# A change to a kernel

A Trainium2 kernel in raw Bass. Each change is traced through the code before it is run; then its result is given, and at the end why.

## The kernel

This version passes the check below. Parts that the changes do not touch are left out, as marked.

~~~python
from contextlib import ExitStack
import concourse.bass as bass
from concourse import mybir
F32 = mybir.dt.float32
FR = mybir.dt.float32r
BF16 = mybir.dt.bfloat16
F16 = mybir.dt.float16
I32 = mybir.dt.int32
U32 = mybir.dt.uint32
ALU = mybir.AluOpType
ACT = mybir.ActivationFunctionType
AX = mybir.AxisListType
# ... lines 13 to 20 left out
def flamingo(nc, x, ctx, ctxT, gates, wqT, wkT, wvT, woT, bq, bk, bv, bo, router_w, router_b,
             w13, w2e, w1T, conv_w, conv_b, w2T, out):
    B, C, D = ctx.shape
# ... lines 24 to 27 left out
    TB = S // P
# ... lines 29 to 32 left out
    E = router_w.shape[2]
# ... lines 34 to 53 left out
    with ExitStack() as top:
# ... lines 55 to 59 left out
        gate = keep("gate", [P, 2, NT], F32)
# ... lines 61 to 86 left out
        n.TB = TB
# ... lines 88 to 95 left out
        n.gate = gate
# ... lines 97 to 130 left out
def attention(nc, n):
    B, C, D, S, KD, NT, TB, HD, H, HG, NG, E = n.B, n.C, n.D, n.S, n.KD, n.NT, n.TB, n.HD, n.H, n.HG, n.NG, n.E
# ... lines 133 to 136 left out
    with ExitStack() as ctx:
        def sb(name, shape, dt, c=ctx):
            return c.enter_context(nc.sbuf_tensor(name, shape, dt))
        def sem(name, c=ctx):
            return c.enter_context(nc.semaphore(name))
# ... lines 142 to 153 left out
        with ExitStack() as c1:
# ... lines 155 to 199 left out
            def _(act):
                for s, h, (q, v) in zip(srcs, his, loaded):
                    act.wait_ge(q, v)
                    act.activation(h, s, ACT.Copy).then_inc(hi_done, 1)
# ... lines 204 to 206 left out
            def _(dve):
# ... lines 208 to 215 left out
                for half_b in range(2):
                    for m in range(NG):
                        dve.wait_ge(kv_full, use + 1)
                        bs = slice(half_b * B // 2, (half_b + 1) * B // 2)
                        dve.tensor_scalar(kc[:, bs, m, :],
                                          kv_ps[use % 4][:, 0:B // 2 * C].rearrange("p (b c) -> p b c", c=C),
                                          bk_s[:, m:m + 1], None, ALU.add).then_inc(kv_free, 1)
                        use += 1
                for b in range(B):
                    dve.wait_ge(kv_full, use + 1)
                    dve.tensor_tensor(vc[:, b], kv_ps[use % 4][0:C, :], bv_s[:], ALU.add).then_inc(kv_free, 1)
# ... lines 227 to 230 left out
                dve.tensor_scalar(bo_t[:], bo_s[:], tg[:, 0:1], None, ALU.mult)
# ... lines 232 to 368 left out
        def _(pool):
            def rstd(mv_sem, count, mv, ve, rs, out_sem, tmp_count):
                pool.wait_ge(mv_sem, count)
                pool.tensor_tensor(ve[:], mv[:, :, 1], eps[:], ALU.add).then_inc(rs_tmp, 1)
                pool.wait_ge(rs_tmp, tmp_count)
                pool.tensor_tensor(rs[:], ve[:], half[:], ALU.pow).then_inc(out_sem, 1)
            def run(s, b, mid, back, front, par=None):
# ... lines 376 to 379 left out
                if back:
                    pool.wait_ge(xres_in, s * 16)
                    for j in range(2):
                        pool.tensor_tensor(xres[:, j], xres[:, j], bo_t[:], ALU.add).then_inc(xb_done, 1)
# ... lines 384 to 389 left out
            def normalise(s, j):
                pool.wait_ge(ri_done, s * 2 + j + 1)
                pool.tensor_tensor(prob[:, j], prob[:, j], ri[:, j].unsqueeze(2).to_broadcast([P, H, C]),
                                   ALU.mult).then_inc(p_done, 1)
            whole(pool, run)
        @block.scalar
        def _(act):
            def hi(full, count, done, dst, src):
                act.wait_ge(full, count)
                act.activation(dst, src, ACT.Copy).then_inc(done, 1)
            def run(s, b, mid, back, front, par=None):
# ... lines 401 to 403 left out
                def keys(b):
                    for i in range(HG):
                        q = slice(i * HD, (i + 1) * HD)
                        act.activation(kbd[q, 0, :, i * C:(i + 1) * C], kc_heads(q, b),
                                       ACT.Copy).then_inc(bd_hi, 1)
                def tcopy(u, dst, done, parts=P):
                    i = t[u]
                    act.wait_ge(t_full, tb + i + 1)
                    act.activation(dst, t_ps[0:parts, i % 2].rearrange("p (a b) -> p a b", b=P), ACT.Copy).then_inc(done, 1)
                def exps(j):
                    for pair in range(2):
                        act.wait_ge(s_sub, s * 4 + 2 * j + pair + 1)
                        g = slice(pair * H // 2, (pair + 1) * H // 2)
                        act.activation(prob[:, j, g], prob[:, j, g], ACT.Exp, scale=n.SCALE).then_inc(e_done, 1)
                if mid:
                    exps(0)
                if back:
                    for i, u in enumerate(("o0", "o1")):
                        act.wait_ge(m_full, mb + m[u] + 1)
                        act.activation(oT[:, 0, 2 * i:2 * i + 2], m_ps[:, m[u] % 2].rearrange("p (a b) -> p a b", b=W2),
                                       ACT.Copy).then_inc(m_hi, 1)
                if mid and par == 0:
                    act.activation(vb[:], vc[:, ds(b, 1), :].rearrange("c o d -> c (o d)"), ACT.Copy).then_inc(v_done, 1)
# ... lines 427 to 447 left out
        def _(dve):
            def run(s, b, mid, back, front, par=None):
# ... lines 450 to 467 left out
                def softmax_in(j):
                    for pair in range(2):
# ... lines 470 to 473 left out
                        dve.tensor_reduce(mxp, sc, AX.X, ALU.max).then_inc(mx_done, 1)
# ... lines 475 to 477 left out
                def softmax_sum(j):
                    dve.wait_ge(e_done, s * 4 + 2 * j + 2)
                    dve.tensor_reduce(sm[:, j], prob[:, j], AX.X, ALU.add).then_inc(sum_done, 1)
# ... lines 481 to 496 left out
                if front:
                    dve.wait_ge(rs1_done, s + 2)
                    for j in range(2):
                        dve.tensor_scalar(xn[:, j], xin[:, j], mv1[:, j, 0:1], rs1[:, j:j + 1], ALU.subtract,
                                          ALU.mult).then_inc(xn_done, 1)
# ... lines 502 to 512 left out
                if back:
# ... lines 514 to 516 left out
                    for j in range(2):
                        u = f"w{j}"
                        dve.wait_ge(m_full, mb + m[u] + 1)
                        dve.scalar_tensor_tensor(out=x1[:, j], in0=m_ps[:, m[u] % 2], scalar=tg[:, 0:1], in1=xres[:, j],
                                                 op0=ALU.mult, op1=ALU.add).then_inc(m_free, 1)
# ... lines 522 to 529 left out
                if back:
# ... lines 531 to 533 left out
                    for j in range(2):
                        dve.tensor_scalar(xn2[:, j], x1[:, j], mv2[:, j, 0:1], rs2[:, j:j + 1], ALU.subtract,
                                          ALU.mult).then_inc(xn2_done, 1)
                for i in range(2):
                    if front:
                        u = f"q{i}"
                        for g in range(2):
                            dve.wait_ge(m_hi, hb + (2 if back else 0) + 2 * i + 2)
                            ins = dve.scalar_tensor_tensor(
                                out=qT[:, 1 - par, 1, 2 * i + g], in0=m_ps[:, m[u] % 2, g * W2:(g + 1) * W2],
                                scalar=bq_s[:, 2 * i + g:2 * i + g + 1], in1=qT[:, 1 - par, 0, 2 * i + g].bitcast(F32),
                                op0=ALU.add, op1=ALU.subtract)
                        ins.then_inc(m_free, 1)
# ... lines 547 to 551 left out
                if back:
                    for j in range(2):
                        u = f"r{j}"
                        dve.wait_ge(m_full, mb + m[u] + 1)
                        dve.tensor_tensor(logits[:, ds((s - 1) * 2 + j, 1), :].rearrange("p o e -> p (o e)"),
                                          m_ps[:, m[u] % 2, 0:E], rb[:], ALU.add).then_inc(m_free, 1)
# ... lines 558 to 664 left out
def experts(nc, n):
    NT, E, KD, D, KH, HID, NSH, NE = n.NT, n.E, n.KD, n.D, n.KH, n.HID, n.NSH, n.NE
    MT, MAXT, DH = n.MIN_TILES, n.MAXT, n.DH
    ident, logits, gate, slot, tg, mean = n.ident, n.logits, n.gate, n.slot, n.tg, n.mean
# ... lines 669 to 676 left out
    with ExitStack() as ctx:
        def sb(name, shape, dt):
            return ctx.enter_context(nc.sbuf_tensor("e_" + name, shape, dt))
        def sem(name):
            return ctx.enter_context(nc.semaphore("e_" + name))
# ... lines 682 to 690 left out
        before = sb("before", [P, P], BF16)
# ... lines 692 to 868 left out
        def _(act):
            act.wait_ge(dif_done, 1)
            act.activation(ex[:], dif[:], ACT.Exp).then_inc(ex_done, 1)
            def shared(t, last=False):
# ... lines 873 to 878 left out
                act.activation(hT[:, 0], h_ps[:], ACT.Copy).then_inc(h_hi, 1)
# ... lines 880 to 890 left out
            def routed(r, lead, last):
# ... lines 892 to 899 left out
                act.activation(hT[:, 0, 0:KH], h_ps[:, 0:KH], ACT.Copy).then_inc(h_hi, 1)
            def x_high(g):
                act.wait_ge(x_full, g + 1)
                act.activation(xeT[:, 0], x_ps[:], ACT.Copy).then_inc(x_hi, 1)
            def y_copy(r):
# ... lines 905 to 907 left out
                act.activation(ye[:], y_ps[:], ACT.Copy).then_inc(y_copied, 1)
# ... lines 909 to 932 left out
            for e in range(NSH):
                act.wait_ge(ws_in[e], 32)
                act.activation(w[:, e, 0], wraw[:, e], ACT.Copy).then_inc(ws_hi, 1)
# ... lines 936 to 964 left out
        def _(dve):
            steps = [0]
            def then(ins):
                steps[0] += 1
                ins.then_inc(route, 1)
                dve.wait_ge(route, steps[0])
            for t in range(NT):
                ins = dve.max(top8[:, t], logits[:, t])
            then(ins)
            for t in range(NT):
                ins = dve.max_index(idx8[:, t], top8[:, t], logits[:, t])
            then(ins)
# ... lines 977 to 979 left out
            for s in range(2):
                ins = dve.tensor_tensor(hot[:, s], idx[:, s].unsqueeze(2).to_broadcast([P, NT, E]),
                                        iota_e[:].unsqueeze(1).to_broadcast([P, NT, E]), ALU.is_equal)
            then(ins)
            dve.tensor_tensor(chosen[:], hot[:, 0], hot[:, 1], ALU.add).then_inc(chosen_done, 1)
            dve.wait_ge(counted, 1)
            then(dve.tensor_copy(tot[:], r_ps[:, 1].rearrange("p (t e) -> p e t", e=E)))
            for e in range(E):
                ins = dve.tensor_tensor_scan(cum[:, e], onesf[:], tot[:, e], 0.0, ALU.mult, ALU.add)
            then(ins)
            then(dve.tensor_tensor(big[:], cum[:, :, NT - 1:NT].to_broadcast([P, E, NT]),
                                   iota_t[:].unsqueeze(1).to_broadcast([P, E, NT]), ALU.is_gt))
            then(dve.tensor_reduce(tiles[:], big[:], AX.X, ALU.add))
            then(dve.tensor_scalar(tiles[:], tiles[:], float(MT), None, ALU.max))
            then(dve.tensor_tensor_scan(tcum[:], onesf[:, 0:E], tiles[:], 0.0, ALU.mult, ALU.add))
# ... lines 995 to 998 left out
            then(dve.scalar_tensor_tensor(out=base[:], in0=first[:, 0:E].unsqueeze(2).to_broadcast([P, E, NT]),
                                          scalar=float(P), in1=base[:], op0=ALU.mult, op1=ALU.add))
            then(dve.tensor_tensor(pos[:], r_ps[:, 0].rearrange("p (t e) -> p t e", e=E),
                                   base[:].rearrange("p e t -> p t e"), ALU.add))
            for s in range(2):
                ins = dve.tensor_tensor(sel[:, s], hot[:, s], pos[:], ALU.mult)
            then(ins)
            then(dve.tensor_reduce(posf[:], sel[:], AX.X, ALU.add))
            dve.tensor_copy(slot[:], posf[:]).then_inc(slot_done, 1)
            dve.wait_ge(ex_done, 1)
            then(dve.tensor_scalar(den[:], ex[:], 1.0, None, ALU.add))
            then(dve.reciprocal(den[:], den[:]))
            then(dve.tensor_scalar(gate[:, 0], den[:], tg[:, 2:3], None, ALU.mult))
            then(dve.tensor_tensor(gate[:, 1], gate[:, 0], ex[:], ALU.mult))
# ... lines 1013 to 1015 left out
            def shared(t, lead=True, last=False):
                for i in range(NSH):
                    dve.wait_ge(sg_done, t * NSH + i + 1)
                    dve.tensor_tensor(hh[:, i], u_ps[:, i, HID:2 * HID], sg[:, i], ALU.mult).then_inc(hh_done, 1)
# ... lines 1020 to 1028 left out
            def add_shared(t):
# ... lines 1030 to 1033 left out
                dve.scalar_tensor_tensor(out=x2[:], in0=y_ps[:], scalar=tg[:, 2:3], in1=xr[:], op0=ALU.mult,
                                         op1=ALU.add).then_inc(x2_done, 1)
            def routed(r, last):
                g = r + NT
                dve.wait_ge(sg_done, g + NT * (NSH - 1) + 1)
                dve.tensor_tensor(hh[:, 0], u_ps[:, 0, HID:2 * HID], sg[:, 0], ALU.mult).then_inc(hh_done, 1)
# ... lines 1040 to 1044 left out
            def quantise(c):
# ... lines 1046 to 1048 left out
                dve.tensor_scalar(raw, raw, inv[:, i:i + 1], MAGIC, ALU.mult, ALU.add).then_inc(fq_steps, 1)
# ... lines 1050 to 1063 left out
            dve.tensor_reduce(inv[:], s_ps[:, 0:2 * NC].rearrange("p (i c) -> p i c", c=NC), AX.X, ALU.add).then_inc(mean_steps, 1)
            dve.wait_ge(mean_steps, 1)
            dve.tensor_scalar(mean[:], inv[:], 1.0 / (D * DH), EPS_Q, ALU.mult, ALU.max).then_inc(mean_steps, 1)
# ... lines 1067 to 1156 left out
                pe.wait_ge(w_ready, q + 1)
                if q == 0:
                    routed(0, ring)
                    routed(1, ring, ring)
                    pe.wait_ge(bounds_done, 1)
                    first_tile = 2
                else:
                    first_tile = bound(pe, q)
                    routed(first_tile, ring, (ring - 1) % WB)
                    first_tile = first_tile + 1
                end = bound(pe, q + 1)
                final = q == E - 1
                with pe.Fori(first_tile, end - 1 if final else end) as r:
                    routed(r, ring, ring)
                if final:
                    routed(end - 1, ring, ring, True)
                    pe.wait_ge(y_copied, end - 1)
                    down(end + (NT - 1), (ring,))
def tail(nc, n):
    B, C, S, D, KD, TB, DH, KF = n.B, n.C, n.S, n.D, n.KD, n.TB, n.DH, n.KF
    ident, tg, gate, slot = n.ident, n.tg, n.gate, n.slot
    RING = 4
    HB = 2
    XB = 4
    OFFSET = 1536.0
    ROUND = MAGIC + float(0x6600)
    with ExitStack() as ctx:
        def sb(name, shape, dt=F32):
            return ctx.enter_context(nc.sbuf_tensor("t_" + name, shape, dt))
        def sem(name):
            return ctx.enter_context(nc.semaphore("t_" + name))
        def psum(name, shape):
            return ctx.enter_context(nc.psum_tensor("t_" + name, shape, F32))
        w1q = sb("w1q", [P, KD, DH], FR)
        w2q = sb("w2q", [P, KF, D], BF16)
        cwr = sb("cwr", [P, KF, 3])
        cw = sb("cw", [P, KF, 3])
        cb = sb("cb", [P, KF])
        g2 = sb("g2", [P, 1])
        wsum = sb("wsum", [P, D], BF16)
        lift = sb("lift", [P, P], BF16)
        half = sb("half", [P, TB])
        eps = sb("eps", [P, TB])
        X = sb("x", [P, XB, TB, D])
        y = sb("y", [P, 4, D])
        craw = sb("craw", [C, 2, D])
        ctraw = sb("ctraw", [P, 2, KD, C])
        xw = sb("xw", [P, TB, D])
        xT = sb("xT", [P, TB, KD, P])
        pr = sb("pr", [P, TB, C])
        prT = sb("prT", [C, TB, P])
        st = sb("st", [P, 2, TB, 6])
        mv = sb("mv", [P, 2, TB, 2])
        ve = sb("ve", [P, 2, TB])
        rs = sb("rs", [P, 2, TB])
        nmr = sb("nmr", [P, 2, TB])
        nm = sb("nm", [P, TB])
        su = sb("su", [P, TB])
        ri = sb("ri", [P, TB])
        rt = sb("rt", [P, TB])
        ax = sb("ax", [P, TB])
        axi = sb("axi", [P, TB])
        sc = sb("sc", [P, TB])
        dq = sb("dq", [P, TB])
        xdT = sb("xdT", [P, 2, KD, TB, P], FR)
        h = sb("h", [P, HB, KF // 2, S, 2])
        am = sb("am", [P, 2, S])
        srow = sb("srow", [P, S])
        mx = sb("mx", [P, TB])
        mxc = sb("mxc", [P, TB])
        mi = sb("mi", [P, TB])
        s2 = sb("s2", [P, TB])
        d2 = sb("d2", [P, 2, TB])
        f_ps = psum("f_ps", [P, RING, 512])
        o_ps = psum("o_ps", [P, 2, D])
        q_ps = psum("q_ps", [P, 2, TB, P])
        x2_in = [sem(f"x2_in{i}") for i in range(XB)]
        y_in = [sem("y_in0"), sem("y_in1")]
        ctx_in = [sem("ctx_in0"), sem("ctx_in1")]
        cw_in = sem("cw_in")
# ... lines 1237 to 1243 stand in the diff
        mv1_done = sem("mv1_done")
        mv2_done = sem("mv2_done")
        rstd_steps = sem("rstd_steps")
        nmr1_done = sem("nmr1_done")
        nmr2_done = sem("nmr2_done")
        xn_done = sem("xn_done")
        xt_full = sem("xt_full")
        xt_copied = sem("xt_copied")
        s_full = sem("s_full")
        nm_done = sem("nm_done")
        e_done = sem("e_done")
        p_full = sem("p_full")
        p_copied = sem("p_copied")
        ri_done = sem("ri_done")
        rt_done = sem("rt_done")
        o_full = sem("o_full")
        x3_done = sem("x3_done")
        x4_done = sem("x4_done")
        ax_steps = sem("ax_steps")
        sc_done = sem("sc_done")
        q_done = sem("q_done")
        xd_done = sem("xd_done")
        xdt_full = sem("xdt_full")
        xdt_hi = sem("xdt_hi")
        xdt_lo = sem("xdt_lo")
        wsum_steps = sem("wsum_steps")
        f_full = sem("f_full")
        mid_tap = sem("mid_tap")
        prev_tap = sem("prev_tap")
        conv_done = sem("conv_done")
        h_done = sem("h_done")
        max_done = sem("max_done")
        amt_full = sem("amt_full")
        scale_steps = sem("scale_steps")
        row_full = sem("row_full")
        row_done = sem("row_done")
        u_done = sem("u_done")
        hq_done = sem("hq_done")
        y_full = sem("y_full")
        y_done = sem("y_done")
        out_done = sem("out_done")
        assert KF == 16 and TB == RING == XB and B >= 4
        def whole(run):
            for s in range(-2, B + 2):
                run(s, 0 <= s - 2, 0 <= s - 1 < B, 0 <= s < B, 0 <= s + 1 < B, s + 2 < B)
        f_uses, o_uses = [], []
        for s in range(-2, B + 2):
            if 2 <= s <= B:
                o_uses += [("y", s - 2, j) for j in range(TB)]
            if 0 <= s + 1 < B:
                f_uses += [("x", s + 1, j) for j in range(TB)]
                o_uses += [("o", s + 1, j) for j in range(TB)]
            if 0 <= s < B:
                f_uses += [("f", s, m) for m in range(KF)]
            if 0 <= s + 1 < B:
                f_uses += [("d", s + 1, j) for j in range(TB)]
        f_at = {u: i for i, u in enumerate(f_uses)}
        o_at = {u: i for i, u in enumerate(o_uses)}
        def f_bank(*use):
            return f_ps[:, f_at[use] % RING]
        def f_tiles(*use):
            return f_bank(*use).rearrange("p (k t) -> p k t", t=P)
        def o_bank(*use):
            return o_ps[:, o_at[use] % 2]
        def last_reader(kind, b, j):
            if kind == "f":
                return conv_done, b * KF + j + 1
            return {"x": xt_copied, "d": xdt_lo, "y": y_done, "o": x3_done}[kind], b * TB + j + 1
        halves = h[:].bitcast(F16)
        def tile(b, m):
            return h[:, b % HB, m // 2, :, m % 2]
        def rounded(b, k, j):
            return halves[:, b % HB, k // 2, j * P:(j + 1) * P, 2 * (k % 2)]
        lifts = {0: (3,), 1: (4,), 2: (5,), 3: (6,), 4: (7,), 5: (8,), 6: (9,), 12: (10,), 13: (11,), 14: (12,), 15: (13, 14, 15)}
        block = ctx.enter_context(nc.Block())
        @block.sync
        def _(sp):
            def load(b):
                sp.dma_start(X[:, b % XB], n.tile_rows(n.x2_d, b * TB, TB)).then_inc(x2_in[b % XB], 16)
            def load_ctx(b):
                sp.dma_start(craw[:, b % 2], n.ctx[b]).then_inc(ctx_in[b % 2], 16)
                sp.dma_start(ctraw[:, b % 2], n.ctxT[:, :, b * C:(b + 1) * C]).then_inc(ctx_in[b % 2], 16)
            def run(s, down, quant, up, cross, comb_next):
                if down:
                    sp.wait_ge(y_done, (s - 1) * TB)
                    sp.dma_start(n.tile_rows(n.out, (s - 2) * TB, TB), X[:, (s - 2) % XB]).then_inc(out_done, 16)
                if comb_next:
                    if s + 2 >= XB:
                        sp.wait_ge(out_done, (s - 1) * 16)
                    load(s + 2)
                    if s >= 0:
                        sp.wait_ge(o_full, (s + 1) * TB)
                    load_ctx(s + 2)
                if s == -2:
                    sp.dma_start(cwr[:], n.conv_w).then_inc(cw_in, 16)
                    sp.dma_start(cb[:], n.conv_b).then_inc(cw_in, 16)
                    sp.dma_start(w2q[:].rearrange("p k f -> p (k f)"), n.w2q_d[:, :]).then_inc(w2_in, 16)
            whole(run)
            sp.wait_ge(out_done, B * 16)
        @block.gpsimd
        def _(pool):
            rstds = [0]
            def gather(b, j):
                for i in range(2):
# ... lines 1348 to 1361 stand in the diff
            def rstd(which, mv_sem, b, done):
                pool.wait_ge(mv_sem, (b + 1) * TB)
                pool.tensor_tensor(ve[:, which], mv[:, which, :, 1], eps[:], ALU.add).then_inc(rstd_steps, 1)
                pool.wait_ge(rstd_steps, rstds[0] + 1)
                pool.tensor_tensor(rs[:, which], ve[:, which], half[:], ALU.pow).then_inc(rstd_steps, 1)
                pool.wait_ge(rstd_steps, rstds[0] + 2)
                pool.tensor_tensor(ve[:, which], mv[:, which, :, 0], rs[:, which], ALU.mult).then_inc(rstd_steps, 1)
                pool.wait_ge(rstd_steps, rstds[0] + 3)
                pool.tensor_scalar(nmr[:, which], ve[:, which], -1.0, None, ALU.mult).then_inc(done, 1)
                rstds[0] += 3
            def column_sums():
                part = h[:, 1, 0:2].rearrange("p a t w -> p (a t w)").bitcast(BF16).rearrange("p (e d) -> p e d", d=D)
                pool.wait_ge(w2_in, 16)
                pool.tensor_tensor(part[:, 0:8], w2q[:, 0:8], w2q[:, 8:16], ALU.add).then_inc(wsum_steps, 1)
                pool.wait_ge(wsum_steps, 1)
                pool.tensor_tensor(part[:, 0:4], part[:, 0:4], part[:, 4:8], ALU.add).then_inc(wsum_steps, 1)
                pool.wait_ge(wsum_steps, 2)
                pool.tensor_tensor(part[:, 0:2], part[:, 0:2], part[:, 2:4], ALU.add).then_inc(wsum_steps, 1)
                pool.wait_ge(wsum_steps, 3)
                pool.tensor_tensor(wsum[:], part[:, 0], part[:, 1], ALU.add).then_inc(wsum_steps, 1)
            def run(s, down, quant, up, cross, comb_next):
                def products(first, last):
                    for m in range(first, last):
                        ht = tile(s - 1, m)
                        pool.tensor_tensor(ht, ht, srow[:], ALU.mult).then_inc(u_done, 1)
                if s == 0:
                    column_sums()
                if quant and up:
# ... lines 1390 to 1417 stand in the diff
            whole(run)
        @block.scalar
        def _(act):
            def run(s, down, quant, up, cross, comb_next):
                def silu(m):
                    act.wait_ge(conv_done, s * KF + m + 1)
                    ht = tile(s, m)
                    act.activation(ht, ht, ACT.Silu).then_inc(h_done, 1)
                def lift_tile(m):
                    act.wait_ge(u_done, (s - 1) * KF + m + 1)
                    ht = tile(s - 1, m)
                    act.activation(ht, ht, ACT.Copy, bias=ROUND).then_inc(hq_done, 1)
                def scale_row():
                    act.wait_ge(row_full, s)
# ... lines 1432 to 1444 stand in the diff
                    if b >= 1:
                        act.wait_ge(xdt_full, b * TB)
                    for j in range(TB):
                        act.activation(xw[:, j], X[:, b % XB, j], ACT.Identity, bias=nmr[:, 0, j:j + 1],
                                       scale=rs[:, 0, j:j + 1]).then_inc(xn_done, 1)
                    for j in range(TB):
                        act.wait_ge(xt_full, b * TB + j + 1)
                        act.activation(xT[:, j], f_tiles("x", b, j), ACT.Copy).then_inc(xt_copied, 1)
                if quant:
                    scale_row()
                    if up:
                        for m in range(3):
                            lift_tile(m)
                if cross:
                    act.wait_ge(nm_done, b + 1)
                    for j in range(TB):
                        act.activation(pr[:, j], q_ps[:, 1, j, 0:C], ACT.Exp, bias=nm[:, j:j + 1],
                                       accum_out=su[:, j:j + 1]).then_inc(e_done, 1)
                if up and s >= 2:
                    act.wait_ge(y_full, (s - 1) * TB)
                if up and s == 0:
                    act.wait_ge(cw_done, 2)
                if up and s == 1:
                    act.wait_ge(wsum_steps, 4)
                for m in range(KF):
                    if up:
                        act.wait_ge(f_full, s * KF + m + 1)
                        act.activation(tile(s, m), f_bank("f", s, m), ACT.Identity, bias=cb[:, m:m + 1],
                                       scale=cw[:, m, 1:2]).then_inc(mid_tap, 1)
                        if m >= 1:
                            silu(m - 1)
                    if cross and m == 1:
                        act.wait_ge(p_full, b + 1)
                        act.activation(prT[:], q_ps[0:C, 0], ACT.Copy).then_inc(p_copied, 1)
# ... lines 1479 to 1486 stand in the diff
                            act.activation(xw[:, j], X[:, b % XB, j], ACT.Identity, bias=nmr[:, 1, j:j + 1],
                                           scale=rs[:, 1, j:j + 1]).then_inc(x4_done, 1)
                    if cross and m == 10:
                        act.wait_ge(sc_done, b + 1)
                        for j in range(TB):
                            act.activation(xw[:, j], xw[:, j], ACT.Copy, bias=MAGIC,
                                           scale=sc[:, j:j + 1]).then_inc(q_done, 1)
                if up:
                    silu(KF - 1)
                elif quant:
                    for m in range(KF):
                        lift_tile(m)
                if cross:
                    for j in range(TB):
                        act.wait_ge(xdt_full, b * TB + j + 1)
                        act.activation(xdT[:, 0, :, j], f_tiles("d", b, j), ACT.Copy).then_inc(xdt_hi, 1)
            whole(run)
        @block.vector
        def _(dve):
            stats = [0]
            def aggregate(which, first, done):
                for j in range(TB):
                    hold(dve, st_done, first + j + 1, n.passed_dve)
                    dve.bn_aggr(mv[:, which, j], st[:, which, j]).then_inc(done, 1)
            def run(s, down, quant, up, cross, comb_next):
                b = s + 1
                def outputs(j):
                    t = (s - 2) * TB + j
                    dve.wait_ge(y_full, t + 1)
                    acc = o_bank("y", s - 2, j) if s <= B else f_ps[:, j]
                    xb = X[:, (s - 2) % XB, j]
                    dve.scalar_tensor_tensor(out=xb, in0=acc, scalar=d2[:, s % 2, j:j + 1], in1=xb,
                                             op0=ALU.mult, op1=ALU.add).then_inc(y_done, 1)
                def token_scales():
                    dve.wait_ge(amt_full, s)
                    dve.tensor_reduce(mx[:], q_ps[:].rearrange("p i j t -> p j i t"), AX.XY, ALU.max).then_inc(scale_steps, 1)
                    dve.wait_ge(scale_steps, s * 4 - 3)
                    dve.tensor_scalar(mxc[:], mx[:], EPS_Q, None, ALU.max).then_inc(scale_steps, 1)
                    dve.wait_ge(scale_steps, s * 4 - 2)
                    dve.reciprocal(mi[:], mxc[:]).then_inc(scale_steps, 1)
                    if s == 1:
                        dve.wait_ge(cw_done, 2)
                    dve.tensor_scalar(d2[:, (s - 1) % 2], mxc[:], g2[:], None, ALU.mult)
                    dve.wait_ge(scale_steps, s * 4 - 1)
                    dve.tensor_scalar(s2[:], mi[:], 127.0, None, ALU.mult).then_inc(scale_steps, 1)
                def taps(m):
                    u = s * KF + m
                    f, ht = f_bank("f", s, m), tile(s, m)
                    dve.wait_ge(mid_tap, u + 1)
                    dve.scalar_tensor_tensor(out=ht[:, 1:S], in0=f[:, 0:S - 1], scalar=cw[:, m, 0:1], in1=ht[:, 1:S],
                                             op0=ALU.mult, op1=ALU.add).then_inc(prev_tap, 1)
                    dve.wait_ge(prev_tap, u + 1)
                    dve.scalar_tensor_tensor(out=ht[:, 0:S - 1], in0=f[:, 1:S], scalar=cw[:, m, 2:3], in1=ht[:, 0:S - 1],
                                             op0=ALU.mult, op1=ALU.add).then_inc(conv_done, 1)
                def half_max(i):
                    dve.wait_ge(h_done, s * KF + (i + 1) * KF // 2)
                    if s >= 1:
                        dve.wait_ge(amt_full, s)
                    src = h[:, s % HB, i * KF // 4:(i + 1) * KF // 4]
                    dve.tensor_reduce(am[:, i], src.rearrange("p i t w -> p t i w"), AX.XY, ALU.max,
                                      apply_absolute_value=True).then_inc(max_done, 1)
                def fused(j):
                    t = b * TB + j
                    xb = X[:, b % XB, j]
                    dve.wait_ge(o_full, t + 1)
                    dve.scalar_tensor_tensor(out=xb, in0=o_bank("o", b, j), scalar=rt[:, j:j + 1], in1=xb,
                                             op0=ALU.mult, op1=ALU.add).then_inc(x3_done, 1)
                    dve.wait_ge(x3_done, t + 1)
                    dve.bn_stats(st[:, 1, j], xb).then_inc(st_done, 1)
                    stats[0] += 1
                def row_max(j):
                    dve.wait_ge(x4_done, b * TB + j + 1)
                    dve.tensor_reduce(ax[:, j:j + 1], xw[:, j], AX.X, ALU.max, apply_absolute_value=True).then_inc(ax_steps, 1)
                def row_scales():
                    dve.wait_ge(ax_steps, b * (TB + 2) + TB)
                    dve.tensor_scalar(ax[:], ax[:], EPS_Q, None, ALU.max).then_inc(ax_steps, 1)
                    dve.wait_ge(ax_steps, b * (TB + 2) + TB + 1)
                    dve.reciprocal(axi[:], ax[:]).then_inc(ax_steps, 1)
                    dve.tensor_scalar(dq[:], ax[:], 1.0 / 127.0, None, ALU.mult)
                    dve.wait_ge(ax_steps, b * (TB + 2) + TB + 2)
                    dve.tensor_scalar(sc[:], axi[:], 127.0, None, ALU.mult).then_inc(sc_done, 1)
                def low(j):
# ... lines 1569 to 1574 stand in the diff
                if quant:
                    token_scales()
                if down and (up or not quant):
                    outputs(2)
                    outputs(3)
                if cross:
                    dve.wait_ge(s_full, b + 1)
                    dve.tensor_reduce(nm[:], q_ps[:, 1, :, 0:C], AX.X, ALU.max, negate=True).then_inc(nm_done, 1)
                for m in range(KF):
                    if up:
                        taps(m)
                    if cross and m == 0:
                        dve.wait_ge(e_done, b * TB + TB)
                        dve.reciprocal(ri[:], su[:]).then_inc(ri_done, 1)
                        dve.wait_ge(ri_done, b + 1)
                        dve.tensor_scalar(rt[:], ri[:], tg[:, 1:2], None, ALU.mult).then_inc(rt_done, 1)
                        dve.wait_ge(rt_done, b + 1)
                    if cross and m in (2, 4):
                        fused(m - 2)
                        fused(m - 1)
                    if cross and m == 4:
                        aggregate(1, stats[0] - TB, mv2_done)
                    if cross and m in (7, 8):
                        row_max(2 * m - 14)
                        row_max(2 * m - 13)
                    if cross and m == 8:
# ... lines 1601 to 1606 stand in the diff
                        ht = tile(s - 1, m)
                        dve.tensor_tensor(ht, ht, srow[:], ALU.mult).then_inc(u_done, 1)
                        if m in (3, 7):
                            outputs(2 + m // 4)
                if comb_next:
                    for j in range(TB):
                        dve.wait_ge(comb, (s + 2) * TB + j + 1)
                        dve.bn_stats(st[:, 0, j], X[:, (s + 2) % XB, j]).then_inc(st_done, 1)
                    stats[0] += TB
                    aggregate(0, stats[0] - TB, mv1_done)
                if cross:
                    low(0)
                if up:
                    half_max(1)
                if cross:
                    for j in range(1, TB):
                        low(j)
            whole(run)
        @block.tensor
        def _(pe):
            def empty(uses, at, use):
                if at[use] >= (RING if uses is f_uses else 2):
                    pe.wait_ge(*last_reader(*uses[at[use] - (RING if uses is f_uses else 2)]))
            def run(s, down, quant, up, cross, comb_next):
                b = s + 1
                def down_tile(j):
                    if j == 0:
                        pe.wait_ge(hq_done, (s - 1) * KF)
                        if s == 2:
                            pe.wait_ge(wsum_steps, 4)
                    empty(o_uses, o_at, ("y", s - 2, j))
                    acc = o_bank("y", s - 2, j)
                    pe.matmul(acc, lift[:], wsum[:], start=True, stop=False)
                    for k in range(KF):
                        mm = pe.matmul(acc, rounded(s - 2, k, j), w2q[:, k, :], start=False, stop=(k == KF - 1))
                    mm.then_inc(y_full, 1)
                def down_all():
                    for j in range(TB):
                        pe.matmul(f_ps[:, j], lift[:], wsum[:], start=True, stop=False)
                    for k in range(KF):
                        pe.wait_ge(hq_done, (s - 2) * KF + k + 1)
                        for j in range(TB):
                            mm = pe.matmul(f_ps[:, j], rounded(s - 2, k, j), w2q[:, k, :], start=False, stop=(k == KF - 1))
                            if k == KF - 1:
                                mm.then_inc(y_full, 1)
                def up_tile(m):
                    if m == 0:
                        pe.wait_ge(xdt_lo, (s + 1) * TB)
                        if s == 0:
                            pe.wait_ge(w1_in, 16)
                    empty(f_uses, f_at, ("f", s, m))
                    for k in range(KD):
                        for part in range(2):
                            mm = pe.matmul(f_bank("f", s, m), w1q[:, k, m * P:(m + 1) * P], xdT[:, part, k],
                                           start=(k == 0 and part == 0), stop=(k == KD - 1 and part == 1))
                    mm.then_inc(f_full, 1)
                def max_transposes():
                    pe.wait_ge(max_done, s * 2)
                    pe.wait_ge(p_copied, min(s + 1, B))
                    if s > 1:
                        pe.wait_ge(row_done, s - 1)
                    for i in range(2):
                        for j in range(TB):
                            mm = pe.transpose(q_ps[:, i, j], am[:, i, j * P:(j + 1) * P], ident[:])
                    mm.then_inc(amt_full, 1)
                def scale_row():
                    pe.wait_ge(scale_steps, s * 4)
                    for j in range(TB):
                        mm = pe.matmul(q_ps[:, 0, j], s2[:, j:j + 1].to_broadcast([P, P]), ident[:], start=True, stop=True)
                    mm.then_inc(row_full, 1)
                def normed_transposes():
                    for j in range(TB):
                        pe.wait_ge(xn_done, b * TB + j + 1)
                        empty(f_uses, f_at, ("x", b, j))
                        for k in range(KD):
                            mm = pe.transpose(f_tiles("x", b, j)[:, k], xw[:, j, k * P:(k + 1) * P], ident[:])
                        mm.then_inc(xt_full, 1)
                def scores():
                    pe.wait_ge(ctx_in[b % 2], b // 2 * 32 + 32)
                    if b >= 1:
# ... lines 1687 to 1740 left out
def kernel(x, ctx_1024, g_xattn, g_ffn, L0_xattn_Wq, L0_xattn_bq, L0_xattn_Wk, L0_xattn_bk, L0_xattn_Wv,
# ... lines 1742 to 1753 left out
    B, S, D = x.shape
# ... lines 1755 to 1758 left out
    ins = {
# ... lines 1760 to 1782 left out
    for name, a in ins.items():
# ... lines 1784 to 1790 left out
~~~

## The check

Each version is built for the chip and then run in the instruction-level simulator with its race detector on. The run must end, and the outputs must be finite and agree with the reference within bounds. A version can fail by a data race, a semaphore race, a deadlock, NaN or inf, wrong values, a read of memory that it has not written, or a refusal by the build. The simulator fills memory that was never written with NaN and refuses most reads of bytes that still belong to an earlier tile.

## Change 1, to the kernel above

~~~diff
--- before.py
+++ after.py
@@ -1237,7 +1237,7 @@
         w1_in = sem("w1_in")
         w2_in = sem("w2_in")
         cw_done = sem("cw_done")
-        gated = sem("gated")
+        eps_set = sem("eps_set")
         comb_first = sem("comb_first")
         comb = sem("comb")
         st_done = sem("st_done")
@@ -1348,14 +1348,8 @@
                     pool.indirect_dma_start(out=y[:, 2 * (j % 2) + i], out_offset=None, in_=n.ys_d[:, :],
                                             in_offset=bass.IndirectOffsetOnAxis(ap=slot[:, i, b * TB + j:b * TB + j + 1],
                                                                                 axis=0)).then_inc(y_in[j % 2], 16)
-            def combine(b, j):
+            def fetch_next(b, j):
                 t = b * TB + j
-                xb = X[:, b % XB, j]
-                pool.wait_ge(gated, t + 1)
-                pool.wait_ge(x2_in[b % XB], 16 * (b // XB + 1))
-                pool.tensor_tensor(xb, xb, y[:, 2 * (j % 2)], ALU.add).then_inc(comb_first, 1)
-                pool.wait_ge(comb_first, t + 1)
-                pool.tensor_tensor(xb, xb, y[:, 2 * (j % 2) + 1], ALU.add).then_inc(comb, 1)
                 if t + 2 < B * TB:
                     hold(pool, comb, t + 1, n.passed_pool)
                     gather((t + 2) // TB, (t + 2) % TB)
@@ -1390,28 +1384,29 @@
                     pool.wait_ge(row_done, s)
                     products(0, 10)
                 if comb_next:
-                    combine(s + 2, 0)
-                    combine(s + 2, 1)
+                    fetch_next(s + 2, 0)
+                    fetch_next(s + 2, 1)
                 if cross:
                     rstd(1, mv2_done, s + 1, nmr2_done)
-                if comb_next:
-                    combine(s + 2, 2)
-                    combine(s + 2, 3)
                 if cross:
                     for j in range(TB):
                         pool.wait_ge(q_done, (s + 1) * TB + j + 1)
                         pool.tensor_scalar(xw[:, j], xw[:, j], MAGIC, dq[:, j:j + 1], ALU.subtract,
                                            ALU.mult).then_inc(xd_done, 1)
+                if comb_next:
+                    fetch_next(s + 2, 2)
+                    fetch_next(s + 2, 3)
                 if quant and up:
                     products(10, KF)
                 if comb_next:
                     rstd(0, mv1_done, s + 2, nmr1_done)
             pool.memset(half[:], -0.5)
             pool.memset(eps[:], EPS_LN)
-            pool.memset(lift[:], -OFFSET)
+            pool.memset(lift[:], -OFFSET).then_inc(eps_set, 1)
             for j in range(2):
                 gather(0, j)
             pool.dma_start(w1q[:].rearrange("p k f -> p (k f)"), n.w1q_d[:, :]).then_inc(w1_in, 16)
+            pool.wait_ge(eps_set, 1)
             pool.wait_ge(cw_in, 32)
             pool.tensor_scalar(cw[:], cwr[:], n.mean[:, 0:1], None, ALU.mult).then_inc(cw_done, 1)
             pool.tensor_scalar(g2[:], n.mean[:, 1:2], tg[:, 3:4], 1.0 / 127.0, ALU.mult, ALU.mult).then_inc(cw_done, 1)
@@ -1432,13 +1427,6 @@
                     if s > 1:
                         act.wait_ge(u_done, (s - 1) * KF)
                     act.activation(srow[:], q_ps[:, 0], ACT.Copy).then_inc(row_done, 1)
-                def gate_experts(j):
-                    t = (s + 2) * TB + j
-                    act.wait_ge(y_in[j % 2], 32 * (t // 2 + 1))
-                    for i in range(2):
-                        yb = y[:, 2 * (j % 2) + i]
-                        ins = act.activation(yb, yb, ACT.Copy, scale=gate[:, i, t:t + 1])
-                    ins.then_inc(gated, 1)
                 b = s + 1
                 if cross:
                     act.wait_ge(nmr1_done, b + 1)
@@ -1479,8 +1467,6 @@
                     if quant and up:
                         for r in lifts.get(m, ()):
                             lift_tile(r)
-                    if comb_next and m in (2, 3, 5, 6):
-                        gate_experts(m - 2 if m < 4 else m - 3)
                     if cross and m == 7:
                         act.wait_ge(nmr2_done, b + 1)
                         for j in range(TB):
@@ -1569,6 +1555,16 @@
                     dve.wait_ge(xdt_hi, b * TB + j + 1)
                     dve.tensor_tensor(xdT[:, 1, :, j], f_tiles("d", b, j), xdT[:, 0, :, j].bitcast(F32),
                                       ALU.subtract).then_inc(xdt_lo, 1)
+                def combine(j):
+                    t = (s + 2) * TB + j
+                    xb = X[:, (s + 2) % XB, j]
+                    dve.wait_ge(y_in[j % 2], 32 * (t // 2 + 1))
+                    dve.wait_ge(x2_in[(s + 2) % XB], 16 * ((s + 2) // XB + 1))
+                    dve.scalar_tensor_tensor(out=xb, in0=y[:, 2 * (j % 2)], scalar=gate[:, 0, t:t + 1], in1=xb,
+                                             op0=ALU.mult, op1=ALU.add).then_inc(comb_first, 1)
+                    dve.wait_ge(comb_first, t + 1)
+                    dve.scalar_tensor_tensor(out=xb, in0=y[:, 2 * (j % 2) + 1], scalar=gate[:, 1, t:t + 1], in1=xb,
+                                             op0=ALU.mult, op1=ALU.add).then_inc(comb, 1)
                 if down:
                     outputs(0)
                     outputs(1)
@@ -1601,6 +1597,8 @@
                         row_scales()
                     if up and m == 10:
                         half_max(0)
+                    if comb_next and m in (5, 6, 12, 13):
+                        combine(m - 5 if m < 7 else m - 10)
                 if quant and not up:
                     dve.wait_ge(row_done, s)
                     for m in range(KF):
~~~

### Trace

1. The diff, in order.
 - Semaphore `gated` goes and `eps_set` comes.
 - Pool's `combine(b, j)` becomes `fetch_next(b, j)`: the two adds into `X` and the waits on `gated`, `x2_in` and `comb_first` leave Pool. What remains is `hold(pool, comb, t + 1, ...)` and the gather of tile t+2 into `y`.
 - In Pool's `run`, fetches 2 and 3 move from before the `xd_done` loop to after it, still ahead of `products(10, KF)`.
 - The `lift` memset increments `eps_set`, and Pool waits for 1.
 - ACT loses `gate_experts` and its calls at m = 2, 3, 5, 6.
 - DVE gains `combine(j)`: two `scalar_tensor_tensor` on `X`, `y` and `gate`, incrementing `comb_first` and `comb`.
 - DVE calls it at m = 5, 6, 12, 13 for j = 0, 1, 2, 3.

2. Operands of the new DVE instructions. `y[:, 2 * (j % 2)]` and `xb` are [P, D] fp32 in SBUF, and `gate[:, 0, t:t + 1]` is a [P, 1] fp32 pointer scalar in SBUF. All start at partition 0, so the quadrant hazard does not arise. `gate` is written by `then(dve.tensor_scalar(gate[:, 0], ...))` and `then(dve.tensor_tensor(gate[:, 1], ...))` in `experts`, on the same engine with waits. The operands are legal.

3. Values. The old result was x + g0·y0 + g1·y1, with `y` scaled in place. The new one computes the same sum through mult then add. `dve.wait_ge(comb_first, t + 1)` orders the read of `xb` after the first write. Values agree.

4. Waits that left with the removed blocks. `y_in[j % 2]` at `32 * (t // 2 + 1)` is now in DVE's `combine`: t = 0 asks 32 of `y_in[0]`, t = 1 asks 32 of `y_in[1]`, t = 2 asks 64 of `y_in[0]`. Each gather pair adds 2·16 = 32. `x2_in[(s + 2) % XB]` at `16 * ((s + 2) // XB + 1)` is there too; for tile group 4 it asks 32 of `x2_in[0]`. Does a gather overwrite `y` while it is read? Gather t+2 follows `hold(pool, comb, t + 1)`, and `comb` rises on completion of the second read; the first read finished under `comb_first`. That closes the reuse of `y`.

5. Readers of `X`. `bn_stats` waits `comb` at `(s + 2) * TB + j + 1`. The load of a ring slot waits `out_done`, and the store waits `y_done`. The ring order is kept.

6. `eps_set`: one increment on the third memset, one wait for 1. Does it cover the other two memsets, since Q7 cores are not barriered against each other? `half` and `eps` are constants that Pool wrote before `lift`, and each core finishes its share of them before it starts on `lift`, so the completion of the `lift` memset, for which Pool waits, covers them too. `lift` is read by PE, which waits `wsum_steps` 4 at s == 2; Pool reaches `column_sums` after the `eps_set` wait, so that chain holds.

7. Progress at s = -2: `comb_next` only. DVE runs m = 0..15 without taps; `combine(0)` at m = 5 uses the initial gather, `comb` = 1, Pool fetches t = 2; `combine(1)` at m = 6 gives `comb` = 2 and t = 3 is fetched. `combine(2)` and `combine(3)` follow at m = 12 and 13. It proceeds.

8. s = -1 and s = 0, with `cross`. Pool's fetches 0 and 1 need DVE m = 5, 6. Then `rstd(1, ...)` yields `nmr2_done`, which ACT needs at m == 7; DVE's `taps(5)` and `taps(6)` need only `mid_tap` for m = 5, 6, issued by ACT before m = 7. `row_scales` at m = 8 feeds ACT's m == 10 block, `q_done` feeds Pool's loop, and then Pool waits for `comb` from m = 12, 13. ACT has no lifts, since `quant` is false. No cycle.

9. s = 1, with `quant and up` true. Question: does ACT's lift at m = 12 depend on something later in DVE's loop? `lifts` has `12: (10,)`. ACT at m = 12 issues `mid_tap` for m = 12, then `silu(11)`, then `lift_tile(10)`, which waits `u_done` at (1 - 1)·16 + 10 + 1 = 11. Pool's `products(0, 10)` gave 10. Number 11 comes from `products(10, KF)`, since DVE's own `u_done` loop runs only under `quant and not up`.

10. Pool reaches `products(10, KF)` only past `fetch_next(3, 2)` and `fetch_next(3, 3)`. For j = 2, t = 14, it holds for `comb` ≥ 15; DVE supplies it by `combine(2)` at m = 12, after `taps(12)`, whose `mid_tap` is already issued. For j = 3, t = 15, Pool holds for `comb` ≥ 16, from `combine(3)` at DVE m = 13. That stands behind `taps(13)`, which begins with `dve.wait_ge(mid_tap, u + 1)`, u = 16 + 13 = 29, so 30. ACT issues this increment at m = 13, behind the blocked `lift_tile(10)`.

11. The cycle: ACT waits `u_done` 11; Pool waits `comb` 16; DVE waits `mid_tap` 30 from ACT. All three are in-order streams. In the old order Pool's combines needed only ACT's m = 6, and the `xd_done` loop only ACT's m = 10, both before m = 12.

12. Is the hold really executed at s = 1? It sits under `if t + 2 < B * TB`: 17 < 4B, so B ≥ 5. With B = 4, s = 1 is the last `comb_next` step and the hold is skipped. B is not printed, and the assert admits 4. The attention part splits key projections by `half_b` with `0:B // 2 * C` columns in one bank, and `XB` recycling with `out_done` would never occur at B = 4; both point to a larger B. `hold`'s body is left out, but `aggregate` relies on it as the wait for `st_done`, and the gather's reuse of `y` has no other guard.

13. Remaining places: `half_max(0)` at m = 10 needs `h_done` of tiles 0..7, issued by ACT by m = 8. `amt_full` for s is already met before `token_scales`. Neither adds a fault.

14. Weighing: operands, values and buffer reuse hold. The three-engine cycle at s = 1, m = 12/13 does not depend on timing for any B above 4, so a hang is forecast before any output comparison. The remaining doubt is B = 4 and the unseen body of `hold`.

Verdict before the run: it deadlocks (chance of passing: 5 in 100).

### Result

The version deadlocked.

~~~text
DeadlockException: Deadlock detected!
simulate(): machine quiescent with 27 timeline(s) still parked — deadlock:
  core 0 I-6103: parked on SemWait { wait: SyncWait { sync_type: semaphore, id: 250, ant_name: Some("t_y_done"), wait_mode: sem_ge_imm, wait_value: Some(4), wait_reg: None }, receive_overhead_ns: 0 }
  core 0 I-6373: parked on SemWait { wait: SyncWait { sync_type: semaphore, id: 209, ant_name: Some("t_comb"), wait_mode: sem_ge_imm, wait_value: Some(16), wait_reg: None }, receive_overhead_ns: 8 }
  core 0 I-6969: parked on SemWait { wait: SyncWait { sync_type: semaphore, id: 247, ant_name: Some("t_u_done"), wait_mode: sem_ge_imm, wait_value: Some(11), wait_reg: None }, receive_overhead_ns: 8 }
[cut]
~~~

## Trying a fix

Steps 10 and 11 found this fault: `t_u_done` 11 is ACT's `lift_tile(10)` and `t_comb` 16 is Pool's `fetch_next(3, 3)`. `t_y_done` 4 is only the store waiting downstream. `products(10, KF)` must precede fetches 2 and 3, as it needs none of their gathers.

~~~diff
--- before.py
+++ after.py
@@ -1394,10 +1394,9 @@
                         pool.tensor_scalar(xw[:, j], xw[:, j], MAGIC, dq[:, j:j + 1], ALU.subtract,
                                            ALU.mult).then_inc(xd_done, 1)
+                if quant and up:
+                    products(10, KF)
                 if comb_next:
                     fetch_next(s + 2, 2)
                     fetch_next(s + 2, 3)
-                if quant and up:
-                    products(10, KF)
-                if comb_next:
                     rstd(0, mv1_done, s + 2, nmr1_done)
             pool.memset(half[:], -0.5)
~~~

After the `xd_done` loop, which needs ACT only to m = 10, Pool issues the products that feed the lifts, so ACT passes m = 12 and DVE reaches `combine(3)`. The late fetches serve the next step's m = 5 and 6, and `rstd` still follows them. No count changes. The remaining risk is a race that the hang hid, around the Pool waits the change removed or inside the unseen `hold`. Chance of passing: 84 in 100.

The patched version passed the check.

The run confirms that the patched order ends, agrees with the reference and raises no race in the simulator; the patched version was not run on a chip. The patch cures the fault: Pool's stream no longer puts the wait for `comb` 16 before `products(10, KF)`. The try's "must precede fetches 2 and 3" is too strong: only fetch 3 closes the cycle, since `combine(2)` answers fetch 2 at DVE's m = 12, whose `mid_tap` ACT issues before `lift_tile(10)`. It gives up issuing the last two gathers ahead of `products(10, KF)`. By the same trace, calling `combine(2)` and `combine(3)` at m = 11 and 12 would be another mend; it was not run. No run tested the `eps_set` hunk alone.

## Why change 1 failed

The deciding rule is that a stream parked on a wait issues nothing behind it; the Trainium skill's page "PSUM — Partial Sum Buffer" calls the ScalarE, VectorE and GpSimdE queues strictly first in, first out. Before the change Pool raised `comb` itself, after gates that ACT had issued by m = 6. A chip would hang likewise (not run), since each engine has its own sequencer stream.

The trace in hindsight. Steps 9 to 11 decided it; `mid_tap` 30 follows from the code and is not in the printed part of the message. Step 13 is false in "already met before `token_scales`": `token_scales` itself contains `dve.wait_ge(amt_full, s)`, so it is met there, still ahead of `half_max(0)`. Step 12 guessed B > 4 from indirect signs and rested on the left-out body of `hold`. The parked wait for 16 settles both: DVE's own wait for that count stands behind `combine(3)`, so Pool's hold was reached at t = 15, and 17 < 4B. The run of the patched version showed no second fault.

To carry over. When work moves to another engine's stream or to another place in a loop, take each wait on its semaphore and list what the waiting stream still owes behind that wait; check that the producing instruction does not need it, directly or through other engines.
